# A change to a kernel

A Trainium2 kernel in raw Bass. Each change is traced through the code before it is run; then its result is given, and at the end why.

## The inputs

From the reference program:

~~~python
kernel_name = 'mk_gnn_resnorm_d4_gnn_r8_f93c7e'
~~~

The reference program's inputs, by name, type and shape:

~~~text
x: float32 [6250, 128]
src: int32 [106250]
dst: int32 [106250]
edge_type_40: int32 [106250]
L0_gnn_rFeatures: float32 [40, 128]
L0_gnn_relation_weights: float32 [40, 128, 128]
L0_gnn_loop_weight: float32 [128, 128]
L1_gnn_W: float32 [128, 256]
L1_gnn_att_src: float32 [4, 64]
L1_gnn_att_dst: float32 [4, 64]
L1_gnn_bias: float32 [256]
L1_gnn_fc_w: float32 [256, 128]
L1_gnn_fc_b: float32 [128]
L2_gnn_W_proj: float32 [128, 128]
L2_gnn_score_src: float32 [1, 4, 32]
L2_gnn_score_tgt: float32 [1, 4, 32]
L2_gnn_W_skip: float32 [128, 128]
L2_gnn_bias: float32 [128]
~~~

## The kernel

This version passes the check below. Parts that the changes do not touch are left out, as marked.

~~~python
import concourse.bass as bass
from concourse import mybir
from contextlib import ExitStack
fp32 = mybir.dt.float32
bf16 = mybir.dt.bfloat16
i32 = mybir.dt.int32
u8 = mybir.dt.uint8
ALU = mybir.AluOpType
ACT = mybir.ActivationFunctionType
AX = mybir.AxisListType
DVE_ENGINE = [mybir.EngineType.DVE]
PE_ENGINE = [mybir.EngineType.PE]
P = 128
D = 128
# ... lines 15 to 17 left out
HEADS = 4
F1 = 64
F2 = 32
CAPS, CD = 8, 16
ROUTINGS = 6
NT = -(-N // P)
NTP = NT + 1
NP = NTP * P
# ... lines 26 to 32 left out
NCH = -(-(EJ + NT) // 16) * 16
CQ = 4
NQ = NCH // CQ
RING = 4
# ... lines 37 to 39 left out
SPLIT_W = 3 * HEADS // 2
BIG = 1e30
def sweep(eng, stages, tiles=None, count=NQ, straight=False):
# ... lines 43 to 48 left out
    first, last = 2, (count - 4) // RING
    for k in range(-4, first * RING):
        peeled(k)
    def turn(i):
        if tiles is not None:
            tiles.load(i * RING + tiles.offset, RING)
        for s in range(RING):
            for off, fn in stages:
                fn(i * RING + (s + off), (s + off) % RING)
# ... lines 58 to 65 left out
def gnn_resnorm_kernel(nc, x_in, src_in, dst_in, type_in, rfeat, relw, loopw,
# ... lines 67 to 69 left out
    with ctx:
        def sb(name, shape, dt, where=ctx):
            return where.enter_context(nc.sbuf_tensor(name, shape, dt))
        def sem(name, where=None):
            if where is None:
                return ctx.enter_context(nc.semaphore(name))
            where.sems.append(nc.alloc_semaphore(name))
            return where.sems[-1]
# ... lines 78 to 87 left out
        ps = ctx.enter_context(nc.psum_tensor("ps", [P, 8, 512], fp32))
        y_tab = nc.dram_tensor("y_tab", [NP * R, D], fp32, kind="Internal").ap()
        t1_tab = nc.dram_tensor("t1_tab", [NP, HEADS * F1 + HEADS + SPLIT_W], fp32, kind="Internal").ap()
        t2_tab = nc.dram_tensor("t2_tab", [NP, HEADS * F2 + HEADS], fp32, kind="Internal").ap()
# ... lines 92 to 97 left out
        x_sb = sb("x_sb", [P, NTP, D], fp32)
        ident = sb("ident", [P, P], fp32)
# ... lines 100 to 107 left out
        early = ctx.enter_context(ExitStack())
        y_row = sb("y_row", [P, NCH], i32, early)
        dl_f = sb("dl_f", [P, NCH], fp32, early)
        with Phase() as ph:
# ... lines 112 to 202 left out
                    def link(ins):
                        n[0] += 1
                        ins.then_inc(s_v, 1)
                        dve.wait_ge(s_v, n[0])
# ... lines 207 to 401 left out
            UN = 4
            GROUPS = NTP * GRP // UN
# ... lines 404 to 437 left out
                def _(pool):
                    for j in range(EJ):
                        nc.gpsimd.indirect_dma_start(
                            out=rec_tab, out_offset=bass.IndirectOffsetOnAxis(ap=row_i[:, j:j + 1], axis=0),
                            in_=pay[:, j, :], in_offset=None).then_inc(s_sc, 16)
                    pool.wait_ge(s_sc, 16 * EJ)
# ... lines 444 to 466 left out
        with Phase() as ph:
# ... lines 468 to 475 left out
            with nc.Block() as block:
                @block.sync
                def _(sp):
                    sp.dma_start(rec[:], rec_tab[0:SLOTS, :].rearrange("(p c) w -> p c w", p=P)).then_inc(s_r, 16)
                    sp.wait_ge(s_d, BL)
                    for b in range(BL):
                        rows = min(P, NCH - b * P)
                        sp.dma_start(dl_tab[b * P:b * P + rows, :], dl_t[0:rows, b, :]).then_inc(s_o, 16)
                    sp.wait_ge(s_o, 16 * BL)
                @block.vector
                def _(dve):
# ... lines 487 to 489 left out
                    v.tensor_copy(y_row[:], rec[:, :, 0]).then_inc(s_c, 1)
                    v.tensor_copy(src_row[:], rec[:, :, 1]).then_inc(s_c, 1)
                    for b in range(BL):
                        rows = min(P, NCH - b * P)
                        dve.wait_ge(s_t, b + 1)
                        v.tensor_copy(dl_t[0:rows, b, :], ps[0:rows, b, 0:P]).then_inc(s_d, 1)
                    dve.wait_ge(s_c, 3)
                @block.tensor
                def _(pe):
                    pe.wait_ge(s_c, 1)
                    for b in range(BL):
                        rows = min(P, NCH - b * P)
                        nc.tensor.transpose(ps[0:rows, b, 0:P], dl_f[:, b * P:b * P + rows], ident[:])\
                          .then_inc(s_t, 1)
# ... lines 504 to 533 left out
        class TilesAhead:
# ... lines 535 to 537 left out
            def load(self, b):
                self.sets.pop(b - 2, None)
                self.sets[b] = nc.values_load_multi_w_load_instructions(
                    chunk_tile[0:1, b * RING * CQ:(b + 1) * RING * CQ], engines=self.engine, min_val=0, max_val=NT,
                    skip_runtime_bounds_check_because="a bucket or a chunk number, bounded where the table is made")[1]
# ... lines 543 to 545 left out
            def __getitem__(self, at):
                q, c = at
                return self.sets[q // RING][q % RING * CQ + c]
        def keep_warm(bank, n):
            for _ in range(n):
                nc.tensor.matmul(ps[:, bank, :], ident_b[:], ident_b[:].unsqueeze(1).broadcast_to([P, 4, P]),
                                 start=True, stop=True)
        def hot_quad(q, out_ap, op=ALU.is_equal):
# ... lines 554 to 625 stand in the diff
            var = sb(f"var_{name}", [P, NTP], fp32, ph)
            std = sb(f"std_{name}", [P, NTP], fp32, ph)
            s_cen = sem(f"centred_{name}", ph)
            s_sq = sem(f"squared_{name}", ph)
            s_var = sem(f"variances_{name}", ph)
            s_std = sem(f"deviations_{name}", ph)
            def dve_part(dve, link):
                v = nc.vector
                link(v.tensor_reduce(mean[:], x_sb[:], AX.X, ALU.add))
                link(v.tensor_scalar(mean[:], mean[:], 1.0 / D, None, ALU.mult))
                v.tensor_tensor(x_sb[:], x_sb[:], mean[:].unsqueeze(2).broadcast_to([P, NTP, D]),
                                ALU.subtract).then_inc(s_cen, 1)
                dve.wait_ge(s_sq, 1)
                link(v.tensor_reduce(var[:], sq[:], AX.X, ALU.add))
                v.tensor_scalar(var[:], var[:], 1.0 / D, 1e-5, ALU.mult, ALU.add).then_inc(s_var, 1)
                dve.wait_ge(s_std, 1)
                link(v.reciprocal(std[:], std[:]))
                link(v.tensor_tensor(x_sb[:], x_sb[:], std[:].unsqueeze(2).broadcast_to([P, NTP, D]), ALU.mult))
            def act_part(act):
                act.wait_ge(s_cen, 1)
                nc.scalar.activation(sq[:], x_sb[:], ACT.Square).then_inc(s_sq, 1)
                act.wait_ge(s_var, 1)
                nc.scalar.activation(std[:], var[:], ACT.Sqrt).then_inc(s_std, 1)
            return dve_part, act_part
        def linker(dve, s, base=0):
            count = [0]
            def link(ins):
                count[0] += 1
                ins.then_inc(s, 1)
                dve.wait_ge(s, base + count[0])
            return link
        acc0 = ctx.enter_context(ExitStack())
        acc = sb("acc", [P, NTP, HEADS * F1 + HEADS], fp32, acc0)
        with Phase() as ph:
            W = D + 1
# ... lines 661 to 672 left out
            with nc.Block() as block:
                @block.sync
                def _(sp):
                    def targets(q, s):
                        if not isinstance(q, int) or q >= RING:
                            sp.wait_ge(s_byt, (q - RING) * 2 + 1)
                        sp.dma_start(dl_b[:, s, :], dl_tab.rearrange("(q c) e -> q (c e)", c=CQ)[bass.ds(q, 1), :]
                                     .broadcast_to([P, CQ * P])).then_inc(s_dl[s], 16)
                    def keep_bytes(q, s):
# ... lines 682 to 684 left out
                        sp.dma_start(hb_tab[:, bass.ds(q * CQ, CQ), :], bytes_0[:, s]).then_inc(s_bst[s], 16)
# ... lines 686 to 689 left out
                def _(pool):
                    pool.wait_ge(s_ini, 2)
                    gather = gather_quads(pool, y_tab, y_row, ring, s_gath, s_sum, D)
                    sweep(pool, [(0, gather)], straight=True)
                @block.vector
                def _(dve):
                    nc.vector.memset(acc[:], 0.0).then_inc(s_ini, 1)
# ... lines 697 to 710 left out
                    tiles = TilesAhead(DVE_ENGINE)
# ... lines 712 to 721 left out
                    sweep(dve, [(1, hot), (0, add), (0, hot_bytes),
                                (0, tiles.ahead)], straight=True)
                @block.tensor
                def _(pe):
                    def total(q, s):
                        pe.wait_ge(s_hot, q + 1)
                        pe.wait_ge(s_gath[s], gathered(q, s))
                        if not isinstance(q, int) or q >= 2:
                            pe.wait_ge(s_acc, (q - 1) * CQ)
                        for c in range(CQ):
                            last = nc.tensor.matmul(ps[:, (s % 2) * CQ + c, 0:W], hots[:, s, c, :], ring[:, s, c, :],
# ... lines 733 to 782 stand in the diff
            link(v.tensor_tensor(rest, exact, parts(0), ALU.subtract))
# ... lines 784 to 864 stand in the diff
            HP = 3 * HEADS
            with Phase() as ph:
                ring = sb(f"ring_{name}", [P, RING, CQ, RW], fp32, ph)
                others = sb(f"others_{name}", [P, RING, CQ, P], bf16, ph)
                parts = sb(f"slot_parts_{name}", [P, RING, CQ * HP], bf16, ph)
                lines = sb(f"lines_{name}", [CQ * HP, RING, P], bf16, ph)
                place_no = sb(f"place_no_{name}", [CQ * HP, CQ * HEADS], fp32, ph)
                pick_3 = sb(f"pick_3_{name}", [CQ * HP, 3, CQ * HEADS], fp32, ph)
# ... lines 873 to 878 left out
                s_l = sem(f"arithmetic_{name}", ph)
# ... lines 880 to 888 left out
                def turned(s):
                    return ps[0:CQ * HP, 4 + s % 2, 0:P // 2].bitcast(bf16)
                with nc.Block() as block:
# ... lines 892 to 917 left out
                    def _(dve):
# ... lines 919 to 935 left out
                        tiles = TilesAhead(DVE_ENGINE)
# ... lines 937 to 1014 left out
                def _(act):
                    act.wait_ge(s_m, 1)
                    nc.scalar.activation(own[:], own[:], ACT.Exp).then_inc(s_g, 1)
        def attend_pairs(name, f, t_tab, keep_tab, exp_n, own):
            hf = HEADS * f
            W = hf + HEADS
# ... lines 1021 to 1023 left out
            OC = 2 * OP
# ... lines 1025 to 1141 left out
                        def add(g, a):
                            dve.wait_ge(s_sum, g * OP + a + 1)
                            if g or a:
                                dve.wait_ge(s_acc, g * OP + a)
                            t = acc[:, bass.ds(tiles[g % 4 * OP + a], 1), 0:W].rearrange("p t w -> p (t w)")
                            v.tensor_tensor(t, ps[:, a, 0:W], t, ALU.add).then_inc(s_acc, 1)
# ... lines 1148 to 1228 left out
        def attend_batches(name, f, t_tab, a_dst, last_neg, top_neg):
            hf = HEADS * f
            W = hf + HEADS
            HW = 3 * HEADS
            BC = 16
            NB = NCH // BC
            ZR, HR, WR, NR = 3, 3, 2, 4
            GROUPS = ((0, 3), (3, 6), (6, 9), (9, 12), (12, 14), (14, 16))
            NG = len(GROUPS)
            with Phase() as ph:
# ... lines 1239 to 1284 left out
                with nc.Block() as block:
                    @block.sync
                    def _(sp):
                        for b in range(NB):
                            if b >= HR:
                                sp.wait_ge(s_hot, b - HR + 1)
                            sp.dma_start(hb[:, b % HR], hb_tab[:, b * BC:(b + 1) * BC, :]).then_inc(s_hb[b % HR], 16)
# ... lines 1292 to 1383 left out
                    def _(act):
# ... lines 1385 to 1389 left out
                        def shift(b):
# ... lines 1391 to 1394 left out
                            nc.scalar.activation(fade[:, s:s + 1], neg[:, before:before + 1], ACT.Exp,
                                                 bias=neg[:, s:s + 1], scale=-1.0)
                            if b >= WR:
                                act.wait_ge(s_sum, NG * (b - WR + 1))
                            nc.scalar.activation(msg[:, b % WR, :, hf:W], low[:, b % WR], ACT.Exp,
                                                 bias=neg[:, s:s + 1]).then_inc(s_e, 1)
                        def hot(b):
                            if b >= WR:
                                act.wait_ge(s_sum, NG * (b - WR + 1))
                            nc.scalar.activation(hots[:, b % WR], hb[:, b % HR, :, P:2 * P], ACT.Copy).then_inc(s_hot, 1)
# ... lines 1405 to 1412 left out
                    def _(pe):
                        tiles = TilesAhead(PE_ENGINE)
                        pe.wait_ge(s_ini, 1)
                        def expand(b):
# ... lines 1417 to 1420 left out
                            for c in range(BC):
                                at = b * BC + c
                                last = nc.tensor.matmul(
# ... lines 1424 to 1426 left out
                            last.then_inc(s_exp, 1)
                        def lanes(b):
                            pe.wait_ge(s_lt, b + 1)
                            nc.tensor.transpose(lane_row(b), lane_top[:, b % NR, :], ident[:]).then_inc(s_row, 1)
                        def spread_top(b):
                            pe.wait_ge(s_rt, b + 1)
                            nc.tensor.matmul(spread(b), one_row[:], run_top[0:1, b % NR:b % NR + 1], start=True, stop=True)\
                              .then_inc(s_bc, 1)
                        def totals(b):
                            pe.wait_ge(s_hot, b + 1)
                            for n, (c0, c1) in enumerate(GROUPS):
# ... lines 1438 to 1443 left out
                                for c in range(c0, c1):
                                    last = nc.tensor.matmul(sums(c), hots[:, b % WR, c, :], msg[:, b % WR, c, :],
                                                            start=True, stop=True)
                                last.then_inc(s_sum, 1)
                        for b in range(-2, NB):
# ... lines 1449 to 1452 left out
                                totals(b)
                            if b + 2 < NB:
                                expand(b + 2)
                                if b + 3 < NB:
                                    tiles.load(b + 3)
        with Phase() as l1:
            a_src = sb("a_src1", [P, NTP, HEADS], fp32, l1)
            a_dst = sb("a_dst1", [P, NTP, HEADS], fp32, l1)
            most = sb("most1", [P, NTP, HEADS], fp32, l1)
# ... lines 1462 to 1517 stand in the diff
                s_l = sem(f"arithmetic_{name}", ph)
                with nc.Block() as block:
                    @block.vector
                    def _(dve):
                        ln_dve(dve, linker(dve, s_l))
# ... lines 1523 to 1557 stand in the diff
                        link(v.tensor_scalar(den[:], den[:], 1e-16, None, ALU.add))
                        link(v.reciprocal(den[:], den[:]))
                        link(v.tensor_tensor(den[:], den[:], rf, ALU.mult))
                        a = acc[:, :, 0:D]
                        link(v.tensor_tensor(a.rearrange("p t (h f) -> p t h f", f=F2),
# ... lines 1563 to 1569 stand in the diff
                        dve.wait_ge(s_ex, 1)
                        link(v.scalar_tensor_tensor(out=x_sb[:], in0=low[:], scalar=-1.0, in1=x_sb[:],
                                                    op0=ALU.add, op1=ALU.add))
                    @block.scalar
                    def _(act):
                        nc.scalar.activation(last_neg[:], last_neg[:], ACT.Exp, bias=top_neg[:, 0:1], scale=-1.0)\
                          .then_inc(s_rf, 1)
                        act.wait_ge(s_low, 1)
                        nc.scalar.activation(low[:], low[:], ACT.Exp).then_inc(s_ex, 1)
        normalize_block("ln2")
        acc0.close()
        early.close()
        with Phase() as l3:
# ... lines 1583 to 1587 left out
            def capsule_norm(dve, link, src, dst, s_from, s_to, base):
# ... lines 1589 to 1591 left out
                nc.vector.nop().then_inc(s_from, 1)
# ... lines 1593 to 1598 left out
            with Phase() as ph:
                s_l = sem("arithmetic_u0", ph)
# ... lines 1601 to 1604 left out
                with nc.Block() as block:
                    @block.vector
                    def _(dve):
                        v = nc.vector
                        link = linker(dve, s_l)
                        capsule_norm(dve, link, x_sb, unit, s_f, s_t, 0)
                        v.nop().then_inc(s_u, 1)
                    @block.scalar
                    def _(act):
                        nc.scalar.activation(u[:], x_sb[:], ACT.Square).then_inc(s_t, 1)
                        act.wait_ge(s_f, 1)
                        nc.scalar.activation(nrm[:], nrm[:], ACT.Sqrt).then_inc(s_t, 1)
                    @block.sync
                    def _(sp):
                        sp.wait_ge(s_u, 1)
                        sp.dma_start(x3_tab.rearrange("(t p) d -> p t d", p=P), unit[:]).then_inc(s_o, 16)
                        sp.wait_ge(s_o, 16)
            def first_round(name):
                OC = 8
                NO = NCH // OC
                ZR, WR = 5, 2
                with Phase() as ph:
                    z = sb(f"z_{name}", [P, ZR, OC, D], fp32, ph)
                    hb = sb(f"hot_bytes_{name}", [P, ZR, OC, 2 * P], u8, ph)
                    wide = sb(f"wide_{name}", [P, WR, OC, P], fp32, ph)
                    hots = sb(f"hots_{name}", [P, WR, OC, P], fp32, ph)
                    msg = sb(f"msg_{name}", [P, WR, OC, D], fp32, ph)
                    prod = sb(f"prod_{name}", [P, OC * CAPS, CD], fp32, ph)
# ... lines 1633 to 1832 left out
            def later_rounds(name, rounds):
                OP = 4
                NO = NPAIR // OP
                OC = 2 * OP
# ... lines 1837 to 2098 left out
                    def _(dve):
                        link = linker(dve, s_l)
                        link(nc.vector.tensor_tensor(x_sb[:], x_sb[:], u[:], ALU.add))
                        ln_dve(dve, link)
                        nc.vector.nop().then_inc(s_x, 1)
                    @block.scalar
                    def _(act):
                        ln_act(act)
                    @block.sync
                    def _(sp):
                        sp.wait_ge(s_x, 1)
                        sp.dma_start(out[0:(NT - 1) * P, :].rearrange("(t p) d -> p t d", p=P),
                                     x_sb[:, 0:NT - 1, :]).then_inc(s_o, 16)
                        sp.dma_start(out[(NT - 1) * P:N, :], x_sb[0:LAST, NT - 1, :]).then_inc(s_o, 16)
                        sp.wait_ge(s_o, 32)
# ... lines 2114 to 2131 left out
~~~

## The check

Each version is built for the chip and then run in the instruction-level simulator with its race detector on. The run must end, and the outputs must be finite and agree with the reference within bounds. A version can fail by a data race, a semaphore race, a deadlock, NaN or inf, wrong values, a read of memory that it has not written, or a refusal by the build. The simulator fills memory that was never written with NaN and refuses most reads of bytes that still belong to an earlier tile.

## Change 1, to the kernel above

~~~diff
--- before.py
+++ after.py
@@ -554,72 +554,6 @@
             return nc.vector.tensor_tensor(
                 out_ap, lane[:].unsqueeze(1).broadcast_to([P, CQ, P]),
                 dl_f[:, bass.ds(q * CQ, CQ)].unsqueeze(2).broadcast_to([P, CQ, P]), op)
-        def project(name, ph, k, weights, width):
-            xs = sb(f"xs_{name}", [P, 2, k * P], fp32, ph)
-            xt = sb(f"xt_{name}", [P, 2, k * P], fp32, ph)
-            s_xs = sem(f"staged_{name}", ph)
-            s_tp = sem(f"transposed_{name}", ph)
-            s_xt = sem(f"stationary_{name}", ph)
-            s_mm = sem(f"product_{name}", ph)
-            s_ev = sem(f"product_read_{name}", ph)
-            def tiles(eng, body):
-                for t in range(2):
-                    body(t, t, True)
-                with eng.Fori(1, NTP // 2 - 1) as i:
-                    for s in range(2):
-                        body(2 * i + s, s, False)
-                for t in range(NTP - 2, NTP):
-                    body(t, t % 2, False)
-            def act_part(act, tile):
-                def stage(t, s, early):
-                    if not early:
-                        act.wait_ge(s_tp, t - 1)
-                    nc.scalar.activation(xs[:, s], tile(t), ACT.Copy).then_inc(s_xs, 1)
-                tiles(act, stage)
-            def pe_part(pe):
-                def turn(t, s, early):
-                    pe.wait_ge(s_xs, t + 1)
-                    if not early:
-                        pe.wait_ge(s_xt, t - 1)
-                    for b in range(k):
-                        last = nc.tensor.transpose(ps[:, 4 + s, b * P:(b + 1) * P],
-                                                   xs[:, s, b * P:(b + 1) * P], ident[:])
-                    last.then_inc(s_tp, 1)
-                def product(t, s, early):
-                    pe.wait_ge(s_xt, t + 1)
-                    if not early:
-                        pe.wait_ge(s_ev, t - 1)
-                    for b in range(k):
-                        last = nc.tensor.matmul(ps[:, s, 0:width], xt[:, s, b * P:(b + 1) * P],
-                                                weights[:, b, :], start=b == 0, stop=b == k - 1)
-                    last.then_inc(s_mm, 1)
-                def step(t, s, early):
-                    product(t, s, early)
-                    if not isinstance(t, int) or t + 2 < NTP:
-                        turn(t + 2, s, False)
-                turn(0, 0, True)
-                turn(1, 1, True)
-                tiles(pe, step)
-            def dve_part(dve, read, ready=None):
-                def copy(t, s, early):
-                    dve.wait_ge(s_tp, t + 1)
-                    if not early:
-                        dve.wait_ge(s_mm, t - 1)
-                    nc.vector.tensor_copy(xt[:, s], ps[:, 4 + s, 0:k * P]).then_inc(s_xt, 1)
-                def step(t, s, early):
-                    dve.wait_ge(s_mm, t + 1)
-                    if ready is not None and not early:
-                        ready(t, s)
-                    read(t, s).then_inc(s_ev, 1)
-                    if not isinstance(t, int) or t + 2 < NTP:
-                        copy(t + 2, s, False)
-                copy(0, 0, True)
-                copy(1, 1, True)
-                tiles(dve, step)
-                dve.wait_ge(s_ev, NTP)
-            return act_part, pe_part, dve_part
-        def tile_of(big):
-            return lambda t: big[:, bass.ds(t, 1), :].rearrange("p t d -> p (t d)")
         def normalizer(name, ph):
             sq = sb(f"sq_{name}", [P, NTP, D], fp32, ph)
             mean = sb(f"mean_{name}", [P, NTP], fp32, ph)
@@ -733,50 +667,6 @@
                                                     start=True, stop=True)
                         last.then_inc(s_sum, 1)
                     sweep(pe, [(0, total)], straight=True)
-        with Phase() as ph:
-            h0 = sb("h0", [P, NTP, D], fp32, ph)
-            wl = sb("wl", [P, 1, D], fp32, ph)
-            deg = sb("deg", [P, NTP], fp32, ph)
-            s_w = sem("loop_weight_in", ph)
-            s_l = sem("arithmetic_0", ph)
-            s_deg = sem("degrees_0", ph)
-            s_rt = sem("degree_roots_0", ph)
-            s_h = sem("h_ready_0", ph)
-            act_p, pe_p, dve_p = project("l0", ph, 1, wl, D)
-            ln_dve, ln_act = normalizer("l0", ph)
-            with nc.Block() as block:
-                @block.sync
-                def _(sp):
-                    sp.dma_start(wl[:, 0, :], loopw).then_inc(s_w, 16)
-                    sp.wait_ge(s_w, 16)
-                @block.vector
-                def _(dve):
-                    v = nc.vector
-                    link = linker(dve, s_l)
-                    v.tensor_scalar(deg[:], acc[:, :, D], 1.0, None, ALU.max).then_inc(s_deg, 1)
-                    dve.wait_ge(s_rt, 1)
-                    link(v.reciprocal(deg[:], deg[:]))
-                    v.tensor_tensor(h0[:], acc[:, :, 0:D], deg[:].unsqueeze(2).broadcast_to([P, NTP, D]),
-                                    ALU.mult).then_inc(s_h, 1)
-                    dve.wait_ge(s_h, 1)
-                    def read(t, s):
-                        a = acc[:, bass.ds(t, 1), 0:D].rearrange("p t d -> p (t d)")
-                        return v.tensor_tensor(a, ps[:, s, 0:D], tile_of(h0)(t), ALU.add)
-                    dve_p(dve, read)
-                    link(v.scalar_tensor_tensor(out=x_sb[:], in0=acc[:, :, 0:D], scalar=0.0, in1=x_sb[:],
-                                                op0=ALU.max, op1=ALU.add))
-                    ln_dve(dve, link)
-                @block.scalar
-                def _(act):
-                    act.wait_ge(s_deg, 1)
-                    nc.scalar.activation(deg[:], deg[:], ACT.Sqrt).then_inc(s_rt, 1)
-                    act.wait_ge(s_h, 1)
-                    act_p(act, tile_of(h0))
-                    ln_act(act)
-                @block.tensor
-                def _(pe):
-                    pe.wait_ge(s_w, 16)
-                    pe_p(pe)
         def split_bf16(link, exact, parts, rest):
             v = nc.vector
             link(v.tensor_copy(parts(0), exact))
@@ -784,81 +674,304 @@
             link(v.tensor_copy(parts(1), rest))
             link(v.tensor_tensor(rest, rest, parts(1), ALU.subtract))
             link(v.tensor_copy(parts(2), rest))
-        def attention_tables(name, ph, f, w_in, s_in, d_in, skip_in, t_tab, a_src, a_dst, skip, split):
+        PIECES = ((0, 16), (16, 32), (32, NTP))
+        FOURS = [(a, min(a + 4, NTP)) for a in range(0, NTP, 4)]
+        def piece_of(g):
+            return min(g // 4, 2)
+        def dense_layer(name, ph, first, k, f, fc_in, fc_b, h_b, w_in, s_in, d_in, skip_in, skip_b,
+                        t_tab, a_src, a_dst, skip):
             hf = HEADS * f
             wide = hf + 2 * HEADS + (D if skip_in is not None else 0)
-            wts = sb(f"wts_{name}", [P, 1, wide], fp32, ph)
+            NG = len(FOURS)
+            RS = 3
+            turn_a, made_a, turn_b = ((0, 1), (2, 3), (4, 5)) if first else ((0, 1, 2, 3), (4, 5), (6, 7))
+            made_b = (6, 7, 0, 1, 2, 3) if first else (0, 1, 2, 3, 4, 5)
+            feats = acc[:, :, 0:k * D]
+            st_a = sb(f"stationary_a_{name}", [P, 2, k, 4 * P], fp32, ph)
+            st_b = sb(f"stationary_b_{name}", [P, 2, 4 * P], fp32, ph)
+            fc = sb(f"fc_{name}", [P, k, D], fp32, ph)
+            wts = sb(f"wts_{name}", [P, wide], fp32, ph)
             att = sb(f"att_{name}", [P, 2, hf], fp32, ph)
-            prod = sb(f"attw_{name}", [P, 2, hf], fp32, ph)
-            rows = sb(f"rows_{name}", [P, 2, hf + HEADS], fp32, ph)
-            if split:
+            attw = sb(f"attw_{name}", [P, 2, hf], fp32, ph)
+            rows = sb(f"rows_{name}", [P, RS, 4, hf + 2 * HEADS], fp32, ph)
+            sq = sb(f"sq_{name}", [P, NTP, D], fp32, ph)
+            mean = sb(f"mean_{name}", [P, NTP], fp32, ph)
+            var = sb(f"var_{name}", [P, NTP], fp32, ph)
+            std = sb(f"std_{name}", [P, NTP], fp32, ph)
+            den = sb(f"den_{name}", [P, NTP, 1 if first else HEADS], fp32, ph)
+            if first:
                 parts = sb(f"parts_{name}", [P, NTP, 3, HEADS], bf16, ph)
                 rest = sb(f"parts_rest_{name}", [P, NTP, HEADS], fp32, ph)
-            s_w = sem(f"weights_in_{name}", ph)
+            else:
+                fcb_b = sb(f"fcb_b_{name}", [P, D], fp32, ph)
+                h_col = sb(f"h_col_{name}", [P, k], fp32, ph)
+                skip_bb = sb(f"skip_bb_{name}", [P, D], fp32, ph)
+            s_fc = sem(f"first_weights_in_{name}", ph)
+            s_w = sem(f"table_weights_in_{name}", ph)
             s_l = sem(f"arithmetic_{name}", ph)
-            s_wt = sem(f"weights_ready_{name}", ph)
+            s_deg = sem(f"degrees_{name}", ph)
+            s_rt = sem(f"degree_roots_{name}", ph)
+            s_wr = sem(f"first_weights_ready_{name}", ph)
+            s_wt = sem(f"table_weights_ready_{name}", ph)
+            s_h = sem(f"features_ready_{name}", ph)
+            s_ta = sem(f"features_turned_{name}", ph)
+            s_sa = sem(f"features_stationary_{name}", ph)
+            s_ma = sem(f"products_made_{name}", ph)
+            s_c = sem(f"products_added_{name}", ph)
+            s_cen = sem(f"centred_{name}", ph)
+            s_sq = sem(f"squared_{name}", ph)
+            s_var = sem(f"variances_{name}", ph)
+            s_std = sem(f"deviations_{name}", ph)
+            s_nrm = sem(f"normalized_{name}", ph)
+            s_tb = sem(f"x_turned_{name}", ph)
+            s_sb = sem(f"x_stationary_{name}", ph)
+            s_mb = sem(f"rows_made_{name}", ph)
+            s_ev = sem(f"rows_read_{name}", ph)
             s_rows = sem(f"rows_ready_{name}", ph)
-            s_all = sem(f"all_tiles_{name}", ph)
-            s_st = [sem(f"rows_stored_even_{name}", ph), sem(f"rows_stored_odd_{name}", ph)]
-            s_as = sem(f"scores_stored_{name}", ph)
-            act_p, pe_p, dve_p = project(name, ph, 1, wts, wide)
-            tab = t_tab.rearrange("(t p) w -> t p w", p=P)
+            s_as = sem(f"scores_copied_{name}", ph)
+            s_all = sem(f"score_parts_ready_{name}", ph)
+            s_ps = sem(f"score_parts_stored_{name}", ph)
+            s_st = [sem(f"rows_stored_{name}_{n}", ph) for n in range(RS)]
+            tab = t_tab.rearrange("(t p) w -> p t w", p=P)
             with nc.Block() as block:
                 @block.sync
                 def _(sp):
-                    sp.dma_start(wts[:, 0, 0:hf], w_in).then_inc(s_w, 16)
+                    sp.dma_start(fc[:], fc_in.rearrange("(k d) n -> d k n", d=P)).then_inc(s_fc, 16)
+                    if not first:
+                        sp.dma_start(h_col[:], h_b.rearrange("(k d) -> d k", d=P)).then_inc(s_fc, 16)
+                        sp.dma_start(fcb_b[:], fc_b.unsqueeze(0).broadcast_to([P, D])).then_inc(s_fc, 16)
+                    sp.dma_start(wts[:, 0:hf], w_in).then_inc(s_w, 16)
                     sp.dma_start(att[:, 0, :], s_in.unsqueeze(0).broadcast_to([P, hf])).then_inc(s_w, 16)
                     sp.dma_start(att[:, 1, :], d_in.unsqueeze(0).broadcast_to([P, hf])).then_inc(s_w, 16)
                     if skip_in is not None:
-                        sp.dma_start(wts[:, 0, hf + 2 * HEADS:wide], skip_in).then_inc(s_w, 16)
-                    with sp.Fori(0, NTP // 2) as i:
-                        for s in range(2):
-                            sp.wait_ge(s_rows, 2 * i + (s + 1))
-                            sp.dma_start(tab[bass.ds(2 * i + s, 1), :, 0:hf + HEADS].rearrange("t p w -> (t p) w"),
-                                         rows[:, s, :]).then_inc(s_st[s], 16)
-                    if split:
+                        sp.dma_start(wts[:, hf + 2 * HEADS:wide], skip_in).then_inc(s_w, 16)
+                        sp.dma_start(skip_bb[:], skip_b.unsqueeze(0).broadcast_to([P, D])).then_inc(s_w, 16)
+                    for g, (a, b) in enumerate(FOURS):
+                        sp.wait_ge(s_rows, b)
+                        sp.dma_start(tab[:, a:b, 0:hf + HEADS], rows[:, g % RS, 0:b - a, 0:hf + HEADS])\
+                          .then_inc(s_st[g % RS], 16)
+                    if first:
                         sp.wait_ge(s_all, 1)
                         sp.dma_start(t_tab[:, hf + HEADS:].rearrange("(t p) w -> p t w", p=P),
-                                     parts[:].rearrange("p t k h -> p t (k h)").bitcast(fp32)).then_inc(s_as, 16)
-                        sp.wait_ge(s_as, 16)
-                    for s in range(2):
-                        sp.wait_ge(s_st[s], 16 * (NTP // 2))
+                                     parts[:].rearrange("p t k h -> p t (k h)").bitcast(fp32)).then_inc(s_ps, 16)
+                        sp.wait_ge(s_ps, 16)
+                    for r in range(RS):
+                        sp.wait_ge(s_st[r], 16 * len(range(r, NG, RS)))
                 @block.vector
                 def _(dve):
                     v = nc.vector
                     link = linker(dve, s_l)
-                    dve.wait_ge(s_w, 48 if skip_in is None else 64)
-                    link(v.tensor_tensor(prod[:], att[:], wts[:, 0:1, 0:hf].broadcast_to([P, 2, hf]), ALU.mult))
-                    v.tensor_reduce(wts[:, 0, hf:hf + 2 * HEADS],
-                                    prod[:].rearrange("p a (h f) -> p (a h) f", f=f), AX.X, ALU.add)\
-                     .then_inc(s_wt, 1)
-                    def free(t, s):
-                        dve.wait_ge(s_st[s], t // 2 * 16 if isinstance(t, int) else (t - s) * 8)
-                    def read(t, s):
-                        if not split and isinstance(t, int) and t == NT:
-                            v.memset(rows[:, s, hf:hf + HEADS], -BIG)
-                            v.tensor_copy(rows[:, s, 0:hf], ps[:, s, 0:hf]).then_inc(s_rows, 1)
+                    if first:
+                        v.tensor_scalar(den[:, :, 0], acc[:, :, D], 1.0, None, ALU.max).then_inc(s_deg, 1)
+                        dve.wait_ge(s_fc, 16)
+                        v.tensor_tensor(fc[:, 0, :], fc[:, 0, :], ident[:], ALU.add).then_inc(s_wr, 1)
+                        dve.wait_ge(s_rt, 1)
+                        link(v.reciprocal(den[:], den[:]))
+                    else:
+                        link(v.reciprocal(den[:], acc[:, :, k * D:k * D + HEADS]))
+                    for a, b in PIECES:
+                        if first:
+                            v.tensor_tensor(feats[:, a:b, :], acc[:, a:b, 0:D],
+                                            den[:, a:b, :].broadcast_to([P, b - a, D]), ALU.mult).then_inc(s_h, 1)
                         else:
-                            v.tensor_copy(rows[:, s, :], ps[:, s, 0:hf + HEADS]).then_inc(s_rows, 1)
-                        if split:
-                            v.tensor_copy(a_src[:, bass.ds(t, 1), :].rearrange("p t h -> p (t h)"),
-                                          ps[:, s, hf:hf + HEADS])
-                        if skip is not None:
-                            v.tensor_copy(skip[:, bass.ds(t, 1), :].rearrange("p t h -> p (t h)"),
-                                          ps[:, s, hf + 2 * HEADS:wide])
-                        return v.tensor_copy(a_dst[:, bass.ds(t, 1), :].rearrange("p t h -> p (t h)"),
-                                             ps[:, s, hf + HEADS:hf + 2 * HEADS])
-                    dve_p(dve, read, free)
-                    if split:
-                        split_bf16(link, a_src[:], lambda k: parts[:, :, k, :], rest[:])
+                            v.tensor_tensor(feats[:, a:b, :].rearrange("p t (h f) -> p t h f", h=HEADS),
+                                            acc[:, a:b, 0:k * D].rearrange("p t (h f) -> p t h f", h=HEADS),
+                                            den[:, a:b, :].unsqueeze(3).broadcast_to([P, b - a, HEADS, k * D // HEADS]),
+                                            ALU.mult).then_inc(s_h, 1)
+                    if not first:
+                        dve.wait_ge(s_fc, 48)
+                        link(v.tensor_tensor(x_sb[:], x_sb[:], fcb_b[:].unsqueeze(1).broadcast_to([P, NTP, D]), ALU.add))
+                    dve.wait_ge(s_w, 48 if skip_in is None else 80)
+                    link(v.tensor_tensor(attw[:], att[:], wts[:, 0:hf].unsqueeze(1).broadcast_to([P, 2, hf]), ALU.mult))
+                    v.tensor_reduce(wts[:, hf:hf + 2 * HEADS], attw[:].rearrange("p a (h f) -> p (a h) f", f=f),
+                                    AX.X, ALU.add).then_inc(s_wt, 1)
+                    def add(g):
+                        a, b = FOURS[g]
+                        dve.wait_ge(s_ma, g + 1)
+                        made = ps[:, made_a[g % 2], 0:(b - a) * D].rearrange("p (t d) -> p t d", d=D)
+                        if first:
+                            v.scalar_tensor_tensor(out=x_sb[:, a:b, :], in0=made, scalar=0.0, in1=x_sb[:, a:b, :],
+                                                   op0=ALU.max, op1=ALU.add).then_inc(s_c, 1)
+                        else:
+                            v.tensor_tensor(x_sb[:, a:b, :], made, x_sb[:, a:b, :], ALU.add).then_inc(s_c, 1)
+                    def centre(p):
+                        a, b = PIECES[p]
+                        dve.wait_ge(s_c, NG if p == 2 else 4 * p + 4)
+                        link(v.tensor_reduce(mean[:, a:b], x_sb[:, a:b, :], AX.X, ALU.add))
+                        link(v.tensor_scalar(mean[:, a:b], mean[:, a:b], 1.0 / D, None, ALU.mult))
+                        v.tensor_tensor(x_sb[:, a:b, :], x_sb[:, a:b, :],
+                                        mean[:, a:b].unsqueeze(2).broadcast_to([P, b - a, D]), ALU.subtract)\
+                         .then_inc(s_cen, 1)
+                    def variance(p):
+                        a, b = PIECES[p]
+                        dve.wait_ge(s_sq, p + 1)
+                        link(v.tensor_reduce(var[:, a:b], sq[:, a:b, :], AX.X, ALU.add))
+                        v.tensor_scalar(var[:, a:b], var[:, a:b], 1.0 / D, 1e-5, ALU.mult, ALU.add).then_inc(s_var, 1)
+                    def scale(p):
+                        a, b = PIECES[p]
+                        dve.wait_ge(s_std, p + 1)
+                        link(v.reciprocal(std[:, a:b], std[:, a:b]))
+                        dve.wait_ge(s_cen, p + 1)
+                        v.tensor_tensor(x_sb[:, a:b, :], x_sb[:, a:b, :],
+                                        std[:, a:b].unsqueeze(2).broadcast_to([P, b - a, D]), ALU.mult)\
+                         .then_inc(s_nrm, 1)
+                    def read(g):
+                        a, b = FOURS[g]
+                        r = g % RS
+                        if g >= RS:
+                            dve.wait_ge(s_st[r], 16 * (g // RS))
+                            dve.wait_ge(s_as, g - RS + 1)
+                        for t in range(a, b):
+                            made = ps[:, made_b[t % 6], :]
+                            dve.wait_ge(s_mb, t + 1)
+                            if skip is not None:
+                                v.tensor_tensor(skip[:, t, :], made[:, hf + 2 * HEADS:wide], skip_bb[:], ALU.add)
+                            if t == NT and not first:
+                                v.memset(rows[:, r, t - a, hf:hf + HEADS], -BIG)
+                                v.tensor_copy(rows[:, r, t - a, hf + HEADS:], made[:, hf + HEADS:hf + 2 * HEADS])
+                                v.tensor_copy(rows[:, r, t - a, 0:hf], made[:, 0:hf]).then_inc(s_rows, 1)
+                            else:
+                                v.tensor_copy(rows[:, r, t - a, :], made[:, 0:hf + 2 * HEADS]).then_inc(s_rows, 1)
+                            v.nop().then_inc(s_ev, 1)
+                    for g in range(4):
+                        add(g)
+                    centre(0)
+                    for g in range(4, 8):
+                        add(g)
+                    variance(0)
+                    centre(1)
+                    scale(0)
+                    for g in range(8, NG):
+                        add(g)
+                    variance(1)
+                    centre(2)
+                    scale(1)
+                    read(0)
+                    variance(2)
+                    read(1)
+                    scale(2)
+                    for g in range(2, NG):
+                        read(g)
+                    dve.wait_ge(s_nrm, 3)
+                    if first:
+                        dve.wait_ge(s_as, NG)
+                        split_bf16(link, a_src[:], lambda n: parts[:, :, n, :], rest[:])
                         v.nop().then_inc(s_all, 1)
+                @block.gpsimd
+                def _(pool):
+                    for g, (a, b) in enumerate(FOURS):
+                        pool.wait_ge(s_rows, b)
+                        if first:
+                            nc.gpsimd.tensor_copy(a_src[:, a:b, :], rows[:, g % RS, 0:b - a, hf:hf + HEADS])
+                        nc.gpsimd.tensor_copy(a_dst[:, a:b, :], rows[:, g % RS, 0:b - a, hf + HEADS:])\
+                          .then_inc(s_as, 1)
                 @block.scalar
                 def _(act):
-                    act_p(act, tile_of(x_sb))
+                    def turned(g):
+                        a, b = FOURS[g]
+                        act.wait_ge(s_ta, g + 1)
+                        if g >= 2:
+                            act.wait_ge(s_ma, g - 1)
+                        for n in range(k):
+                            out_ap = st_a[:, g % 2, n, 0:(b - a) * P]
+                            in_ap = ps[:, turn_a[g % 2 * k + n], 0:(b - a) * P]
+                            if first:
+                                nc.scalar.activation(out_ap, in_ap, ACT.Copy).then_inc(s_sa, 1)
+                            else:
+                                nc.scalar.activation(out_ap, in_ap, ACT.Relu, bias=h_col[:, n:n + 1]).then_inc(s_sa, 1)
+                    def square(p):
+                        a, b = PIECES[p]
+                        act.wait_ge(s_cen, p + 1)
+                        nc.scalar.activation(sq[:, a:b, :], x_sb[:, a:b, :], ACT.Square).then_inc(s_sq, 1)
+                    def root(p):
+                        a, b = PIECES[p]
+                        act.wait_ge(s_var, p + 1)
+                        nc.scalar.activation(std[:, a:b], var[:, a:b], ACT.Sqrt).then_inc(s_std, 1)
+                    def x_turned(g):
+                        a, b = FOURS[g]
+                        act.wait_ge(s_tb, g + 1)
+                        if g >= 2:
+                            act.wait_ge(s_mb, FOURS[g - 2][1])
+                        nc.scalar.activation(st_b[:, g % 2, 0:(b - a) * P], ps[:, turn_b[g % 2], 0:(b - a) * P], ACT.Copy)\
+                          .then_inc(s_sb, 1)
+                    if first:
+                        act.wait_ge(s_deg, 1)
+                        nc.scalar.activation(den[:], den[:], ACT.Sqrt).then_inc(s_rt, 1)
+                    else:
+                        act.wait_ge(s_fc, 48)
+                    for g in range(8):
+                        turned(g)
+                    square(0)
+                    turned(8)
+                    root(0)
+                    turned(9)
+                    turned(10)
+                    square(1)
+                    turned(11)
+                    turned(12)
+                    root(1)
+                    square(2)
+                    x_turned(0)
+                    x_turned(1)
+                    root(2)
+                    for g in range(2, NG):
+                        x_turned(g)
                 @block.tensor
                 def _(pe):
+                    def turn(g):
+                        a, b = FOURS[g]
+                        pe.wait_ge(s_h, piece_of(g) + 1)
+                        if g >= 2:
+                            pe.wait_ge(s_sa, k * (g - 1))
+                        for n in range(k):
+                            for t in range(a, b):
+                                last = nc.tensor.transpose(ps[:, turn_a[g % 2 * k + n], (t - a) * P:(t - a + 1) * P],
+                                                           feats[:, t, n * P:(n + 1) * P], ident[:])
+                        last.then_inc(s_ta, 1)
+                    def product(g):
+                        a, b = FOURS[g]
+                        pe.wait_ge(s_sa, k * (g + 1))
+                        if g >= 2:
+                            pe.wait_ge(s_c, g - 1)
+                        for t in range(a, b):
+                            for n in range(k):
+                                last = nc.tensor.matmul(ps[:, made_a[g % 2], (t - a) * D:(t - a + 1) * D],
+                                                        st_a[:, g % 2, n, (t - a) * P:(t - a + 1) * P], fc[:, n, :],
+                                                        start=n == 0, stop=n == k - 1)
+                        last.then_inc(s_ma, 1)
+                    def x_turn(g):
+                        a, b = FOURS[g]
+                        pe.wait_ge(s_nrm, piece_of(g) + 1)
+                        if g >= 2:
+                            pe.wait_ge(s_sb, g - 1)
+                        for t in range(a, b):
+                            last = nc.tensor.transpose(ps[:, turn_b[g % 2], (t - a) * P:(t - a + 1) * P],
+                                                       x_sb[:, t, :], ident[:])
+                        last.then_inc(s_tb, 1)
+                    def row(g):
+                        a, b = FOURS[g]
+                        pe.wait_ge(s_sb, g + 1)
+                        for t in range(a, b):
+                            if t >= 6:
+                                pe.wait_ge(s_ev, t - 5)
+                            nc.tensor.matmul(ps[:, made_b[t % 6], 0:wide], st_b[:, g % 2, (t - a) * P:(t - a + 1) * P],
+                                             wts[:], start=True, stop=True).then_inc(s_mb, 1)
+                    if first:
+                        pe.wait_ge(s_wr, 1)
+                    else:
+                        pe.wait_ge(s_fc, 48)
+                    turn(0)
+                    for g in range(NG):
+                        if g + 1 < NG:
+                            turn(g + 1)
+                        product(g)
+                    x_turn(0)
                     pe.wait_ge(s_wt, 1)
-                    pe_p(pe)
+                    pe.wait_ge(s_c, NG)
+                    for g in range(NG):
+                        if g + 1 < NG:
+                            x_turn(g + 1)
+                        row(g)
         def source_maximum(name, f, t_tab, keep_tab, most):
             W = HEADS * f + HEADS
             RW = W + SPLIT_W
@@ -1462,56 +1575,12 @@
             own = sb("own1", [P, NTP, HEADS], fp32, l1)
             exp_n = sb("exp_n1", [P, NTP, 3, 2 * HEADS], bf16, l1)
             with Phase() as ph:
-                attention_tables("t1", ph, F1, w1, att_s.rearrange("h f -> (h f)"), att_d.rearrange("h f -> (h f)"),
-                                 None, t1_tab, a_src, a_dst, None, True)
+                dense_layer("d1", ph, True, 1, F1, loopw, None, None, w1, att_s.rearrange("h f -> (h f)"),
+                            att_d.rearrange("h f -> (h f)"), None, None, t1_tab, a_src, a_dst, None)
             source_maximum("m1", F1, t1_tab, k1_tab, most)
             with Phase() as ph:
                 target_rows("n1", ph, a_src, a_dst, most, exp_n, own)
             attend_pairs("e1", F1, t1_tab, k1_tab, exp_n, own)
-        with Phase() as ph:
-            HF = HEADS * F1
-            g1 = sb("g1", [P, NTP, HF], fp32, ph)
-            wf = sb("wf", [P, 2, D], fp32, ph)
-            b_b = sb("b1_b", [P, HF], fp32, ph)
-            fb_b = sb("fb_b", [P, D], fp32, ph)
-            den = sb("den1", [P, NTP, HEADS], fp32, ph)
-            s_w = sem("fc_in", ph)
-            s_l = sem("arithmetic_f1", ph)
-            s_g = sem("g_ready", ph)
-            s_b = sem("bias_added_1", ph)
-            act_p, pe_p, dve_p = project("f1", ph, 2, wf, D)
-            with nc.Block() as block:
-                @block.sync
-                def _(sp):
-                    sp.dma_start(wf[:], fcw.rearrange("(k d) n -> d k n", d=P)).then_inc(s_w, 16)
-                    sp.dma_start(b_b[:], bias1.unsqueeze(0).broadcast_to([P, HF])).then_inc(s_w, 16)
-                    sp.dma_start(fb_b[:], fcb.unsqueeze(0).broadcast_to([P, D])).then_inc(s_w, 16)
-                    sp.wait_ge(s_w, 48)
-                @block.vector
-                def _(dve):
-                    v = nc.vector
-                    link = linker(dve, s_l)
-                    dve.wait_ge(s_w, 48)
-                    link(v.reciprocal(den[:], acc[:, :, HF:HF + HEADS]))
-                    link(v.tensor_tensor(g1[:].rearrange("p t (h f) -> p t h f", f=F1),
-                                         acc[:, :, 0:HF].rearrange("p t (h f) -> p t h f", f=F1),
-                                         den[:].unsqueeze(3).broadcast_to([P, NTP, HEADS, F1]), ALU.mult))
-                    link(v.tensor_tensor(g1[:], g1[:], b_b[:].unsqueeze(1).broadcast_to([P, NTP, HF]), ALU.add))
-                    v.tensor_scalar(g1[:], g1[:], 0.0, None, ALU.max).then_inc(s_g, 1)
-                    v.tensor_tensor(x_sb[:], x_sb[:], fb_b[:].unsqueeze(1).broadcast_to([P, NTP, D]), ALU.add)\
-                     .then_inc(s_b, 1)
-                    dve.wait_ge(s_b, 1)
-                    def read(t, s):
-                        return v.tensor_tensor(tile_of(x_sb)(t), ps[:, s, 0:D], tile_of(x_sb)(t), ALU.add)
-                    dve_p(dve, read)
-                @block.scalar
-                def _(act):
-                    act.wait_ge(s_g, 1)
-                    act_p(act, tile_of(g1))
-                @block.tensor
-                def _(pe):
-                    pe.wait_ge(s_w, 48)
-                    pe_p(pe)
         def normalize_block(name):
             with Phase() as ph:
                 ln_dve, ln_act = normalizer(name, ph)
@@ -1523,35 +1592,27 @@
                     @block.scalar
                     def _(act):
                         ln_act(act)
-        normalize_block("ln1")
         with Phase() as l2:
             a_dst = sb("a_dst2", [P, NTP, HEADS], fp32, l2)
             last_neg = sb("last_neg2", [P, NTP], fp32, l2)
             top_neg = sb("top_neg2", [P, 1], fp32, l2)
             skip = sb("skip2", [P, NTP, D], fp32, l2)
             with Phase() as ph:
-                attention_tables("t2", ph, F2, wproj, sc_s.rearrange("a h f -> (a h f)"),
-                                 sc_t.rearrange("a h f -> (a h f)"), wskip, t2_tab, None, a_dst, skip, False)
+                dense_layer("d2", ph, False, 2, F2, fcw, fcb, bias1, wproj, sc_s.rearrange("a h f -> (a h f)"),
+                            sc_t.rearrange("a h f -> (a h f)"), wskip, bias2, t2_tab, None, a_dst, skip)
             attend_batches("e2", F2, t2_tab, a_dst, last_neg, top_neg)
             with Phase() as ph:
-                b_b = sb("b2_b", [P, D], fp32, ph)
                 low = sb("low2", [P, NTP, D], fp32, ph)
                 den = sb("den2", [P, NTP, HEADS], fp32, ph)
-                s_w = sem("bias2_in", ph)
                 s_l = sem("arithmetic_f2", ph)
                 s_low = sem("negatives_2", ph)
                 s_rf = sem("reference_maxima_2", ph)
                 s_ex = sem("exponentials_f2", ph)
                 with nc.Block() as block:
-                    @block.sync
-                    def _(sp):
-                        sp.dma_start(b_b[:], bias2.unsqueeze(0).broadcast_to([P, D])).then_inc(s_w, 16)
-                        sp.wait_ge(s_w, 16)
                     @block.vector
                     def _(dve):
                         v = nc.vector
                         link = linker(dve, s_l)
-                        dve.wait_ge(s_w, 16)
                         dve.wait_ge(s_rf, 1)
                         rf = last_neg[:].unsqueeze(2).broadcast_to([P, NTP, HEADS])
                         link(v.tensor_tensor(den[:], acc[:, :, D:D + HEADS], rf, ALU.mult))
@@ -1563,7 +1624,6 @@
                                              a.rearrange("p t (h f) -> p t h f", f=F2),
                                              den[:].unsqueeze(3).broadcast_to([P, NTP, HEADS, F2]), ALU.mult))
                         link(v.tensor_tensor(a, a, skip[:], ALU.add))
-                        link(v.tensor_tensor(a, a, b_b[:].unsqueeze(1).broadcast_to([P, NTP, D]), ALU.add))
                         v.tensor_scalar(low[:], a, 0.0, None, ALU.min).then_inc(s_low, 1)
                         link(v.scalar_tensor_tensor(out=x_sb[:], in0=a, scalar=0.0, in1=x_sb[:],
                                                     op0=ALU.max, op1=ALU.add))
~~~

### Trace

1. Hunks in diff order.
- Hunk 1 removes `project` and `tile_of` (double-buffered banks 0, 1, 4, 5).
- Hunk 2 removes the `l0` phase (`h0`, `wl`, `deg`, its normalizer).
- Hunk 3 replaces `attention_tables` by `dense_layer`: `st_a`, `st_b`, `rows` with RS=3, all eight banks, about twenty semaphores, Pool copies.
- Hunk 4 calls `dense_layer("d1")` and drops the `f1` phase.
- Hunk 5 drops `ln1` and calls `dense_layer("d2")` with `bias2`.
- Hunk 6 drops `b_b` and its add.

2. Shapes. `turned(12)` is the last hand-written call of `turned`, so NG should be 13 and NTP 49 to 52; the line of `N` is left out. The old loop over `NTP // 2` needs an even NTP, so 50 or 52. Pieces 0:16, 16:32, 32:NTP match groups 0-3, 4-7, 8-12, and `piece_of` gives 0, 1, 2. Width `wide` is 256+8 = 264 for d1 and 128+8+128 = 264 for d2, inside 512 fp32 of a bank. Four transposes of 128 fill a bank exactly.

3. Do the weights arrive before use? `s_fc` totals 16 for d1 and 48 for d2. `s_w` totals 48 or 80 (five DMAs). Each wait names the full total. The identity is added to `fc` before `s_wr`, and PE waits on it; this replaces the old `+ h0`. `wts[:, hf:hf + 8]` is written by the reduce that raises `s_wt`, which PE waits for. These values are right.

4. Is the math kept? In d1, x += max(feats @ (W+I), 0), as before. In d2 the bias and relu move after the transpose, where `h_col[:, n:n + 1]` is per feature: the partition is the feature there, so a per-partition bias is correct. `fcb_b` is added to `x_sb` under `link` before any `add`. `skip_bb` carries `bias2` into `skip`, so dropping `b_b` balances. Within one bank each product starts with n=0 and finishes before the next t, so clearing the bits harms no open sum.

5. Banks in the first half, g=0, 1, 2. `turn(2)` reuses the bank of `turn(0)` after `s_sa >= k`, so ACT has read group 0. `product(2)` reuses `made_a[0]` after `s_c >= 1`. `st_a` slot 0 is refilled after `s_ma >= 1`. At g=12: `s_sa >= 11k`, `s_c >= 11`, `s_ma >= 11`. All three are completion increments on the real readers.

6. Could the hand order deadlock? DVE adds 0-3, centres, adds 4-7, then waits `s_sq 1`. ACT gives it after `turned(7)`, which needs products up to 5 and hence `s_c >= 4`: available. `scale(0)` needs `root(0)`, behind `turned(8)`, which needs `s_ma >= 7`: product 6 needs `s_c >= 5`, available. `turned(12)` needs product 10 and so `s_c >= 9`, given by `add(8)` after `scale(0)`. `root(1)` needs `variance(1)` after `add(12)`, whose `turned(12)` precedes. `read(0)` needs `x_turned(0)`, which follows `square(2)`, fed by `centre(2)`. `root(2)` follows `x_turned(1)` and needs `variance(2)` after `read(0)`. `x_turn(8)` needs `s_nrm 3`, given before `read(2)`. There is no cycle.

7. Normalization on x. `square(p)` reads x before `s_sq`; `scale(p)` waits `s_std p+1`, which follows it through `s_var`. `x_turn` waits `s_nrm`. Row banks 0-3 (d1) or 0-5 (d2) overlap the early banks, but PE waits `s_c >= NG` first, and `product(12)` has waited for all of `s_sa`.

8. The `rows` ring. `read(3)` waits `s_st[0] >= 16` and `s_as >= 1`; `read(12)` waits `s_st[0] >= 64` and `s_as >= 10`. Group 9 is the fourth store in slot 0, so 64 is its full count. Sync and Pool wait `s_rows >= b`, raised by the copy itself. Pool's operands are all SBUF, hence legal.

9. The six-bank row ring. PE, for t >= 6: `pe.wait_ge(s_ev, t - 5)`, then the matmul into `made_b[t % 6]`. Who raises `s_ev`? DVE issues `v.tensor_copy(rows[:, r, t - a, :], made[:, 0:hf + 2 * HEADS]).then_inc(s_rows, 1)` and then `v.nop().then_inc(s_ev, 1)`. Between the two lines DVE waits neither on `s_rows` nor on anything else. Does the nop's increment mean that the copy has finished? The Trainium skill's PSUM page says a nop is a sequencer instruction that waits only for earlier instructions to be dispatched, and that an increment on a trailing nop is no completion signal.

10. By hand at t=0 and t=6 in d1: both use bank 6. DVE passes `s_mb >= 1`, dispatches the copy of 264 columns, and the nop raises `s_ev` to 1. PE's `row(1)` at t=6 needs `s_ev >= 1` and may write bank 6, columns 0:264. PE's other waits there, `s_sb >= 2` and those of `x_turn(2)`, follow ACT's `x_turned(1)`, not the copy. The same holds mid-way at t=24 against the copy of t=18 and at the last t. Later, `x_turned(g)` waits `s_mb` from PE, not from DVE's copy. A ring wait on `s_st` before a later `read` protects only older groups: before t=12 uses bank 6, `read(1)`'s copy of t=6 is not covered. So nothing orders the read of bank 6 before the matmul that overwrites it.

11. Do the printed passing uses of nop share this? `v.nop().then_inc(s_u, 1)` follows `capsule_norm`, whose body is left out. The `s_x` nop follows `ln_dve`, whose last operation is a `link`, so completion was waited for. The `s_all` nop likewise follows linked copies. The `s_ev` nop has no such wait; in the removed code, `s_ev` was attached to the reading instruction.

12. Other ends. In d2 no engine waits for `s_as` 13 before the block closes; whether the block's exit drains Pool is not printed, so no finding rests on it. Space: `sq`, `rows` and `st_a` replace `g1`, `b_b` and `xs`/`xt`; a total cannot be formed from the printed lines.

13. Weighing. Semaphore totals, order and math close. The `s_ev` increment is unordered with the PSUM read it is meant to report, in d1 from t=6 on. If the simulator's nop retires in engine order, the version would pass; by the chip's stated rule it does not. The forecast is a data race on a PSUM bank between DVE's row copy and PE's row matmul.

Verdict before the run: it fails with a data race (chance of passing: 36 in 100).

### Result

The version was refused by the build.

~~~text
ValueError: Your last dimension for in_L1_gnn_bias ap.ap=[[1, 128], [128, 2]] isn't contiguous! This results in O(n) DMAs for 1 element each. Fix or silence with `dma_start(..., allow_slow_non_contiguous=True)` or `with nc.allow_non_contiguous_dma(reason=...)`, which add [1, 1] padding
  line 2189, in kernel: gnn_resnorm_kernel(nc, *args)
  line 1601, in gnn_resnorm_kernel: dense_layer("d2", ph, False, 2, F2, fcw, fcb, bias1, wproj, sc_s.rearrange("a h f -> (a h f)"),
  line 737, in dense_layer: @block.sync
  line 741, in _: sp.dma_start(h_col[:], h_b.rearrange("(k d) -> d k", d=P)).then_inc(s_fc, 16)
~~~

## Trying a fix

The build refuses the `h_col` load in `dense_layer("d2")`, a line the change adds. With `k=2`, `h_b.rearrange("(k d) -> d k", d=P)` gives `bias1` the pattern `[[1, 128], [128, 2]]`: 128 partitions at step 1, then 2 elements 128 apart, so every element is a transfer of its own. The repair here is to read whole contiguous rows and still put each feature on its partition for the Relu bias. Two rows of 128, multiplied by a 2-by-2 identity on the tensor engine, give that without silencing the check. ACT then copies bank 7, unused until `x_turn(1)`, into `h_col`. The other printed loads in `dense_layer` end in contiguous runs. Separately, step 9's `s_ev` nop reports no completed read; PE can wait for `s_rows`, raised by the copy itself.

~~~diff
--- before.py
+++ after.py
@@ -705,5 +705,7 @@
             else:
                 fcb_b = sb(f"fcb_b_{name}", [P, D], fp32, ph)
+                h_row = sb(f"h_row_{name}", [k, P], fp32, ph)
                 h_col = sb(f"h_col_{name}", [P, k], fp32, ph)
+                s_hc = sem(f"bias_column_{name}", ph)
                 skip_bb = sb(f"skip_bb_{name}", [P, D], fp32, ph)
             s_fc = sem(f"first_weights_in_{name}", ph)
@@ -727,5 +729,4 @@
             s_sb = sem(f"x_stationary_{name}", ph)
             s_mb = sem(f"rows_made_{name}", ph)
-            s_ev = sem(f"rows_read_{name}", ph)
             s_rows = sem(f"rows_ready_{name}", ph)
             s_as = sem(f"scores_copied_{name}", ph)
@@ -739,5 +740,5 @@
                     sp.dma_start(fc[:], fc_in.rearrange("(k d) n -> d k n", d=P)).then_inc(s_fc, 16)
                     if not first:
-                        sp.dma_start(h_col[:], h_b.rearrange("(k d) -> d k", d=P)).then_inc(s_fc, 16)
+                        sp.dma_start(h_row[:], h_b.rearrange("(k d) -> k d", d=P)).then_inc(s_fc, 16)
                         sp.dma_start(fcb_b[:], fc_b.unsqueeze(0).broadcast_to([P, D])).then_inc(s_fc, 16)
                     sp.dma_start(wts[:, 0:hf], w_in).then_inc(s_w, 16)
@@ -833,5 +834,4 @@
                             else:
                                 v.tensor_copy(rows[:, r, t - a, :], made[:, 0:hf + 2 * HEADS]).then_inc(s_rows, 1)
-                            v.nop().then_inc(s_ev, 1)
                     for g in range(4):
                         add(g)
@@ -899,5 +899,7 @@
                         nc.scalar.activation(den[:], den[:], ACT.Sqrt).then_inc(s_rt, 1)
                     else:
-                        act.wait_ge(s_fc, 48)
+                        act.wait_ge(s_hc, 1)
+                        nc.scalar.activation(h_col[:], ps[:, 7, 0:k], ACT.Copy).then_inc(s_hc, 1)
+                        act.wait_ge(s_hc, 2)
                     for g in range(8):
                         turned(g)
@@ -954,5 +956,5 @@
                         for t in range(a, b):
                             if t >= 6:
-                                pe.wait_ge(s_ev, t - 5)
+                                pe.wait_ge(s_rows, t - 5)
                             nc.tensor.matmul(ps[:, made_b[t % 6], 0:wide], st_b[:, g % 2, (t - a) * P:(t - a + 1) * P],
                                              wts[:], start=True, stop=True).then_inc(s_mb, 1)
@@ -961,4 +963,6 @@
                     else:
                         pe.wait_ge(s_fc, 48)
+                        nc.tensor.matmul(ps[:, 7, 0:k], h_row[:], ident[0:k, 0:k], start=True, stop=True)\
+                          .then_inc(s_hc, 1)
                     turn(0)
                     for g in range(NG):
~~~

The source becomes two contiguous rows and `s_fc` still totals 48. PE waits for it, ACT waits for the product and then for its own copy, and `x_turn(1)` reaches bank 7 only through `s_nrm`, which follows ACT's later work. `s_rows` counts one per tile, so `t - 5` keeps its meaning. The new row tile costs 512 bytes per partition. Since nothing ran before the refusal, a race or a wrong value in either layer may still show. Chance of passing: 72 in 100.

The patched version passed the check.

The passing run confirms that reading `bias1` as two contiguous rows satisfies the build and that the product and copy give a usable `h_col`; the patched version was not run on a chip. The patch cures the fault for the check. It keeps the Relu bias, at the price of `h_row`, a semaphore, a product and a copy before the first Relu. Replacing `s_ev` by `s_rows` was not tested alone and is not proven needed by the run.

## Why change 1 failed

The deciding rule is the builder's, as its message puts it: in a raw Bass kernel such as this one, unless the call or an enclosing `with` allows it, a DMA's access pattern with a strided last dimension is refused. The Trainium skill's DMA page gives the cost: a strided last dimension lowers to one descriptor per element. The removed `f1` phase met the rule, because `bias1.unsqueeze(0).broadcast_to([P, HF])` reads whole rows. The d1 call passes because `if not first:` skips the load.

On a chip. The build refuses this version, so no program exists and nothing reaches a chip.

The trace in hindsight. Step 3 stopped short. It counted the DMAs behind `s_fc` and `s_w` and checked who reads the weights, but never wrote out the access pattern of the `h_col` load. Its totals are right, but a total does not show whether the build accepts the load. A build check precedes any race, so it ranks first. The verdict's "fails" held, but not its reason.

Steps 9, 10 and 13 named the `s_ev` nop as a data race. No run tested that: the refused version never executed, and the patched version no longer has the nop. The skill's PSUM page supports the concern. The patched version lets PE wait on `s_rows`, which the last copy from each tile's bank raises; in d2 the reads of `skip` and of the last tile's scores are earlier DVE instructions.

Step 1's "about twenty semaphores" is low: `dense_layer` makes 28, the three of `s_st` included. Step 1 also misplaces a removal: hunk 6 drops only the add of `b_b`, and hunk 5 drops its tile and its load. Step 10 says that the waits of `x_turn(2)` follow `x_turned(1)`. They are `s_sb >= 1`, which follows `x_turned(0)`, and `s_nrm >= 1`, which follows `scale(0)`; neither follows the copy, so the step's conclusion is unchanged.

To carry over. When a change adds a DMA with a rearranged or strided access pattern, write out its step and count pairs and check that the last dimension is contiguous, or that the code allows it not to be, before counting its semaphore.
